# Rebalancing Z peak reductions, DVE rounding slots and the down-weight sign slots around the gate/up phase

A Trainium2 kernel in raw Bass, reviewed for correctness before it was run.

## The reference

~~~python
import numpy as np
import jax
import jax.numpy as jnp
def _softmax(x, axis=-1):
    return jax.nn.softmax(x, axis=axis)
def _gelu(x):
    return jax.nn.gelu(x, approximate=True)
def _silu(x):
    return jax.nn.silu(x)
def _sigmoid(x):
    return jax.nn.sigmoid(x)
def _layernorm(x, axis=-1, eps=1e-05):
    m = jnp.mean(x, axis=axis, keepdims=True)
    v = jnp.var(x, axis=axis, keepdims=True)
    return (x - m) / jnp.sqrt(v + eps)
def _scatter_add(tgt, idx, src, axis=0):
    return tgt.at[idx].add(src)
def _segment_sum(src, seg, n):
    return jax.ops.segment_sum(src, seg, n)
kernel_name = 'mk_flamingo_gated_d1_seqx_r4_b1c8b3'
def setup_inputs(seed: int=0):
    np.random.seed(seed)
    _w = jnp.asarray
    def _rec_inputs():
        import jax
        import jax.numpy as jnp
        _rk = jax.random.key(seed)
        x = 7.22e-05 + 1 * jax.random.normal(jax.random.fold_in(_rk, 1), (16, 128, 512), jnp.float32)
        _lenS = 128 - jax.random.randint(jax.random.fold_in(_rk, 7), (16,), 0, max(1, 128 // 4) + 1, jnp.int32)
        _lenS2 = 128 - jax.random.randint(jax.random.fold_in(_rk, 8), (16,), 0, max(1, 128 // 4) + 1, jnp.int32)
        _ctx_512P = jax.random.normal(jax.random.fold_in(_rk, 11), (16, 16, 128), jnp.float32)
        _ctx_512c = jax.random.dirichlet(jax.random.fold_in(_rk, 511), 0.3 * jnp.ones((16,), jnp.float32), (16, 128))
        _ctx_512t = jnp.einsum('bsk,bkd->bsd', _ctx_512c, _ctx_512P)
        _ctx_512t = _ctx_512t * jax.lax.rsqrt(jnp.mean(jnp.square(_ctx_512t)) + 1e-12) * 0.953939
        ctx_512 = -0.000514642 + 1.00011 * (_ctx_512t + 0.3 * jax.random.normal(jax.random.fold_in(_rk, 611), (16, 128, 128), jnp.float32))
        _g = jax.random.normal(jax.random.fold_in(_rk, 9001), (2, 1), jnp.float32)
        _g = jnp.sign(_g) * jnp.maximum(jnp.abs(_g), 1.0) + (_g == 0) * 1.0
        g_xattn = _g[0]
        g_ffn = _g[1]
        return (x, ctx_512, g_xattn, g_ffn)
    x, ctx_512, g_xattn, g_ffn = _rec_inputs()
    def _L0_xattn_setup():
        import jax, jax.numpy as jnp
        import numpy as np
        import math
        NUM_Q_HEADS = 32
        NUM_KV_HEADS = 8
        key = jax.random.key(seed)
        k1, k2, k3 = jax.random.split(key, 3)
        B, S, E = (2, 512, 512)
        kv_E = NUM_KV_HEADS * (E // NUM_Q_HEADS)
        q = jax.random.normal(k1, (B, S, E), dtype=jnp.float32)
        k = jax.random.normal(k2, (B, S, kv_E), dtype=jnp.float32)
        v = jax.random.normal(k3, (B, S, kv_E), dtype=jnp.float32)
        return {'q': q, 'k': k, 'v': v}
    _L0_xattn_all = _L0_xattn_setup()
    _L0_xattn_in = {k: v for k, v in _L0_xattn_all.items() if k in ()}
    del _L0_xattn_all
    def _L0_ffn_setup():
        import jax, jax.numpy as jnp
        import numpy as np
        EPS = 1e-05
        def fwht(x):
            orig_shape = x.shape
            n = orig_shape[-1]
            x = x.reshape(-1, n)
            h = 1
            while h < n:
                x = x.reshape(-1, n // (2 * h), 2, h)
                a, b = (x[:, :, 0, :], x[:, :, 1, :])
                x = jnp.stack([a + b, a - b], axis=2).reshape(-1, n)
                h *= 2
            return (x * (1.0 / np.sqrt(n))).reshape(orig_shape)
        def act_quant(x):
            scale = 127.0 / jnp.clip(jnp.max(jnp.abs(x), axis=-1, keepdims=True), EPS)
            q = jnp.clip(jnp.round(x * scale), -128.0, 127.0) / scale
            return x + jax.lax.stop_gradient(q - x)
        def weight_quant(w):
            scale = jnp.clip(jnp.mean(jnp.abs(w)), EPS)
            q = jnp.clip(jnp.round(w / scale), -1.0, 1.0) * scale
            return w + jax.lax.stop_gradient(q - w)
        def h_bitlinear(x, w):
            xq = act_quant(fwht(x))
            wq = weight_quant(w)
            return jnp.einsum('bsh,oh->bso', xq, wq)
        key = jax.random.key(seed)
        k1, k2, k3, k4 = jax.random.split(key, 4)
        H, I = (512, 2048)
        B, S = (2, 512)
        hidden_states = jax.random.normal(k1, (B, S, H), dtype=jnp.float32)
        w_gate = jax.random.normal(k2, (I, H), dtype=jnp.float32) * 0.02
        w_up = jax.random.normal(k3, (I, H), dtype=jnp.float32) * 0.02
        w_down = jax.random.normal(k4, (H, I), dtype=jnp.float32) * 0.02
        return {'hidden_states': hidden_states, 'w_gate': w_gate, 'w_up': w_up, 'w_down': w_down}
    _L0_ffn_all = _L0_ffn_setup()
    _L0_ffn_in = {k: v for k, v in _L0_ffn_all.items() if k in ('w_gate', 'w_up', 'w_down')}
    del _L0_ffn_all
    return {'x': x, 'ctx_512': ctx_512, 'g_xattn': g_xattn, 'g_ffn': g_ffn, 'L0_ffn_w_gate': _L0_ffn_in['w_gate'], 'L0_ffn_w_up': _L0_ffn_in['w_up'], 'L0_ffn_w_down': _L0_ffn_in['w_down']}
def reference(x, ctx_512, g_xattn, g_ffn, L0_ffn_w_gate, L0_ffn_w_up, L0_ffn_w_down):
    import jax
    import jax.numpy as jnp
    def _L0_xattn_ref(q, k, v):
        import jax, jax.numpy as jnp
        import numpy as np
        import math
        NUM_Q_HEADS = 32
        NUM_KV_HEADS = 8
        B, S, E = q.shape
        H, KV = (NUM_Q_HEADS, NUM_KV_HEADS)
        D = E // H
        G = H // KV
        scale = math.sqrt(D)
        qh = q.reshape(B, S, KV, G, D).transpose(0, 2, 3, 1, 4)
        kh = k.reshape(B, S, KV, D).transpose(0, 2, 1, 3)
        vh = v.reshape(B, S, KV, D).transpose(0, 2, 1, 3)
        scores = jnp.einsum('bkgsd,bktd->bkgst', qh, kh) / scale
        weights = jax.nn.softmax(scores, axis=-1)
        out = jnp.einsum('bkgst,bktd->bkgsd', weights, vh)
        return out.transpose(0, 3, 1, 2, 4).reshape(B, S, E)
    def _L0_ffn_ref(hidden_states, w_gate, w_up, w_down):
        import jax, jax.numpy as jnp
        import numpy as np
        EPS = 1e-05
        def fwht(x):
            orig_shape = x.shape
            n = orig_shape[-1]
            x = x.reshape(-1, n)
            h = 1
            while h < n:
                x = x.reshape(-1, n // (2 * h), 2, h)
                a, b = (x[:, :, 0, :], x[:, :, 1, :])
                x = jnp.stack([a + b, a - b], axis=2).reshape(-1, n)
                h *= 2
            return (x * (1.0 / np.sqrt(n))).reshape(orig_shape)
        def act_quant(x):
            scale = 127.0 / jnp.clip(jnp.max(jnp.abs(x), axis=-1, keepdims=True), EPS)
            q = jnp.clip(jnp.round(x * scale), -128.0, 127.0) / scale
            return x + jax.lax.stop_gradient(q - x)
        def weight_quant(w):
            scale = jnp.clip(jnp.mean(jnp.abs(w)), EPS)
            q = jnp.clip(jnp.round(w / scale), -1.0, 1.0) * scale
            return w + jax.lax.stop_gradient(q - w)
        def h_bitlinear(x, w):
            xq = act_quant(fwht(x))
            wq = weight_quant(w)
            return jnp.einsum('bsh,oh->bso', xq, wq)
        gate = h_bitlinear(hidden_states, w_gate)
        up = h_bitlinear(hidden_states, w_up)
        return h_bitlinear(jax.nn.silu(gate) * up, w_down)
    x = x + jnp.tanh(g_xattn[0]) * _L0_xattn_ref(_layernorm(x, axis=-1), ctx_512, ctx_512)
    x = x + jnp.tanh(g_ffn[0]) * _L0_ffn_ref(_layernorm(x, axis=-1), L0_ffn_w_gate, L0_ffn_w_up, L0_ffn_w_down)
    return x
_drawn_inputs = setup_inputs
def setup_inputs(seed=0):
    import zlib
    import numpy as np
    out = dict(_drawn_inputs(seed))
    spreads = {}
    factors = {}
    for name, (base, spread) in spreads.items():
        noise = np.random.default_rng([zlib.crc32(name.encode()), seed]).standard_normal(out[name].shape)
        drawn = base * np.exp(spread * noise) if base else spread * noise
        out[name] = jnp.asarray(drawn.astype(out[name].dtype))
    for name, factor in factors.items():
        out[name] = (out[name] * factor).astype(out[name].dtype)
    return out
~~~

## The kernel before

This version passed the check below.

Parts that the change does not touch are left out, as marked.

~~~python
from contextlib import ExitStack
import concourse.bass as bass
from concourse import mybir
F32 = mybir.dt.float32
F32R = mybir.dt.float32r
BF16 = mybir.dt.bfloat16
ALU = mybir.AluOpType
ACT = mybir.ActivationFunctionType
AX_X = mybir.AxisListType.X
P = 128
NB = 16
E = 512
NKV, G, D = 8, 4, 16
NH = NKV * G
HALF = NH // 2
ROWS = 2 * D
SLOT = 32
QUARTERS = 4
LEAD = 7
CHUNK = 4
I = 2048
NC = I // P
NJ = E // P
UB = 4
NU = NB // UB
UT = UB * P
T8 = P // NC
NG = UT // T8
NCH = 12
NGU = 8
GS = 3
CH = 2048
EPS = 1e-5
MAGIC = 12582912.0
C_E = float(E) ** -0.5
C_I = float(I) ** -0.5
QMAX = 127.0
# ... lines 38 to 46 left out
def reach(eng, sem, value):
    if not isinstance(value, int) or value > 0:
        eng.wait_ge(sem, value)
def reach_apart(eng, past, *pairs):
# ... lines 51 to 54 left out
def flamingo_block(nc, x, k_t, v, w, gates, ident, had, had16, g_mask, g_mask_t, t_mask, out):
    with ExitStack() as ctx:
        def sb(name, shape, dt):
            return ctx.enter_context(nc.sbuf_tensor(name, shape, dt))
        sems = {}
        def sem(name):
            if name not in sems:
                sems[name] = ctx.enter_context(nc.semaphore(name))
            return sems[name]
        ps = ctx.enter_context(nc.psum_tensor("ps", [P, 8, 512], F32))
        x_all = sb("x_all", [P, NB, E], F32)
        wst = sb("wst", [P, 25600], F32)
        with nc.sbuf_tensor("reg", [P, 16384], F32) as reg:
            pass
        y_split = nc.sbuf_tensor("y_split", [P, 8, 512], F32R)
# ... lines 70 to 72 left out
        tern = wst[:, 0:NCH * CH // 2].bitcast(BF16)
        tern_gu = tern[:, 0:8 * CH].rearrange("p (k m j o) -> p k m j o", k=NGU, m=2, j=NJ)
        tern_d = tern[:, 8 * CH:12 * CH].rearrange("p (c e) -> p c e", c=NC)
        DOWN_AT = (14336, 15360, 0, 2048, 1024, 4096, 5120, 6144)
        RAW_AT = (0, 1, 2, 3, 4, 5, 6, 11, 12, 13, 14, 15, 7, 8, 9, 10)
        def w_half(h):
            if h >= 2 * NGU:
                return reg[:, DOWN_AT[h - 2 * NGU]:DOWN_AT[h - 2 * NGU] + CH // 2]
            return wst[:, CH // 2 * RAW_AT[h] + 1024:CH // 2 * RAW_AT[h] + 1024 + CH // 2]
        def loaded(eng, h):
            if h < 2 * NGU:
                eng.wait_ge(sem(f"w_in{h // 2}"), 32)
            else:
# ... lines 86 to 110 left out
        X = wst[:, 12288:20480].rearrange("p (g c t) -> p g c t", g=NG, c=NC)
# ... lines 112 to 116 left out
        RING = 4
# ... lines 118 to 120 left out
        Z = reg_rest[:, 4096:12288].rearrange("p (g a) -> p g a", g=NG)
# ... lines 122 to 139 left out
        shift = sb("shift", [P, 2 + UB], F32)
        mhalf = sb("mhalf", [P, 1], F32)
        r_sum = sb("r_sum", [P, 2, HALF], F32)
        tg = sb("tg", [P, 2], F32)
        graw = sb("graw", [P, 2], F32)
        part = sb("part", [P, 2 * NCH], F32)
        wsum = sb("wsum", [P, 3], F32)
        wsc = sb("wsc", [P, 3], F32)
        magics = sb("magics", [P, 2], F32)
        m_magic, p_magic = magics[:, 0:1], magics[:, 1:2]
        w_inv = sb("w_inv", [P, 3], F32)
        wsd_tg = sb("wsd_tg", [P, 1], F32)
        f_max = sb("f_max", [P, 8], F32)
        diag = sb("diag", [P, P], F32)
        q_sc = diag[0:NG, :].rearrange("g (t c) -> g t c", c=NC)
        m8u = sb("m8u", [P, T8], F32)
        q_b = sb("q_b", [P, 512], BF16)
        su = sb("su", [NG, 2, T8], F32)
        mz = sb("mz", [P, NG], F32)
        cz = sb("cz", [NG, 6, T8], F32)
        sel_of = mz[:, 0:2]
        z_sc = sb("z_sc", [P, NG], F32)
        f_sel = sb("f_sel", [P, UB, T8], F32)
        f_toks = sb("f_toks", [P, 2, UB], F32)
        f_tok, f_tok_last = f_toks[:, 0, :], f_toks[:, 1, :]
        C_BANKS = 2
        M_BANK = ps[:, 6, 0:256].bitcast(BF16)
        def row_banks(r):
            return 2 * (r % 3) if r < LEAD else 0
        FIRST_TURN, FIRST_HAD, SECOND_TURN = (0, 3, 6, 9), (2, 5, 8, 11), (6, 9, 12, 15)
        INPUT_PEAK, INPUT_ROUND = {3: 0, 6: 1, 9: 2, 12: 3}, {4: 0, 7: 1, 10: 2, 13: 3}
        PEAKS = {5: 0, 8: 1, 11: 2}
        Y_BANKS, Z_BANKS = (4, 5, 3), (6, 7)
        LAST_DVE, LAST_ACT = (0, 2, 4, 6), (1, 3, 5, 7)
        AHEAD = 11
        KEPT_FILL = {14: (11, 16)}
        LAST_PEAKS = {5: 0, 7: 1, 9: 2, 11: 3, 13: 4, 14: 5}
        KEPT_OUT = {3: 1, 5: 2, 6: 3}
        DOWN_TO, KEPT_TO, LAST_TO = (7, 4, 5, 2), (0, 1, 2, 6), (7, 0, 1, 2)
        ABS_DVE = {b: (3 * b,) for b in range(5)}
        ABS_ACT = {**{b: (3 * b + 1, 3 * b + 2) for b in range(5)}, 5: (15,)}
        SHIFT = {7: (0, 1), 8: (2,), 9: (3, 4), 10: (5,), 11: (6, 7), 12: (8,), 13: (9, 10), 14: (11,), 15: (12, 13)}
        SIGN = {8: (0, 1), 9: (2,), 10: (3, 4), 11: (5,), 12: (6, 7), 13: (8,), 14: (9, 10), 15: (11,)}
        SIGN_LAST = {3: 21, 5: 22, 7: 23}
        SIGN_LATE = {2: 12, 3: 13, 5: 14, 6: 15}
        DOWN_ACT, DOWN_DVE = {0: 16, 1: 18, 4: 20, 5: 22}, {0: 17, 2: 19, 4: 21, 5: 23}
        EARLY_TURN = {7: 0, 9: 1, 11: 2, 13: 3}
        EARLY_HAD = {8: 0, 10: 1, 12: 2, 14: 3}
        EARLY_SECOND = {9: 0, 11: 1, 13: 2, 15: 3}
        MIDDLE = 6
        FIRST_DMA = 5
        SECOND_UNIT = {13: (0, 1), 15: (2, 3)}
        FRONTS = {5: 0, 7: 1, 9: 2, 11: 3}
        G_PLACE = 5
        ROUND_ACT = {9: 0, 11: 1}
        G_BANKS = (0, 2)
        U_BANKS = (1, 3, 6)
        T_BANK = ps[:, 7, :]
        O_BANK = ps[:, 6, :]
        block = ctx.enter_context(nc.Block())
        def attention(step):
            for b in range(17):
                step(b)
        def exists(n):
            return 0 <= n < NB
        def m_count(n):
            return 16 * len(range(FIRST_DMA + (n - FIRST_DMA) % 2, n + 1, 2))
        def m_ready(eng, n):
            if n < FIRST_DMA:
                eng.wait_ge(sem("mt_done"), n + 1)
            else:
                eng.wait_ge(sem(f"m_in{n % 2}"), m_count(n))
        @block.sync
        def _(sp):
            def load_keys(c):
# ... lines 215 to 237 left out
            load_values(1)
            for c in range(NGU):
                for h in (2 * c, 2 * c + 1):
                    sp.dma_start(w_half(h).rearrange("p (j o) -> p j o", j=NJ),
                                 w[:, 0:2 * NJ * I].rearrange("p (m j k o) -> m k p j o", m=2, j=NJ, k=NGU)[h % 2, h // 2]
                                 ).then_inc(sem(f"w_in{c}"), 16)
            load_down(16)
# ... lines 245 to 282 left out
            def turn(u, p, q2, q=q_z):
                if u < NU - 1 and p < 2:
                    sp.wait_ge(sem("rounded_act"), 2 * u + p + 1)
                elif u < NU - 1:
# ... lines 287 to 311 left out
        def _(pool):
# ... lines 313 to 381 left out
            def shift_weights(h):
                m = h % 2 if h < 2 * NGU else 2
                if h == 0 or h == 2 * NGU:
                    pool.wait_ge(sem("inv_done"), 1 + h // (2 * NGU))
                pool.tensor_scalar(w_half(h), w_half(h), w_inv[:, m:m + 1], MAGIC, ALU.mult, ALU.add
                                   ).then_inc(sem("shifted"), 1)
# ... lines 388 to 444 left out
            def front(u, tb):
                n, h, xo = Index(u.reg, UB * u.const + tb, UB), E // 2, x_turn[tb % 2]
                if u.reg is None and n.const == UB:
                    pool.wait_ge(sem("abs_act"), 11 + 4)
                reach(pool, sem("f_ap"), n.times(1, 1))
# ... lines 450 to 457 left out
                pool.tensor_tensor(x4[:, :, 1, :], b4[:, :, 0, :], b4[:, :, 1, :], ALU.subtract).then_inc(sem("f_b2"), 1)
            for h in range(14, 2 * NGU):
                shift_weights(h)
            front_scales(Index(None, 1))
            front(Index(None, 1), 0)
            for h in range(2 * NGU, 2 * NCH):
                shift_weights(h)
            def scale(u):
# ... lines 466 to 480 left out
        def _(pe):
# ... lines 482 to 491 left out
            def quarter(b, j):
# ... lines 493 to 508 left out
                if exists(n):
# ... lines 510 to 514 left out
                    for m, i in enumerate(other):
# ... lines 516 to 521 left out
                        last.then_inc(sem("rows_done"), 1)
                if exists(b) and c > 0:
                    if j == 0:
                        m_ready(pe, b)
# ... lines 526 to 528 left out
            def weigh(n, kvh):
                if not exists(n):
                    return
                if kvh == 0 and n % CHUNK == 0:
                    pe.wait_ge(sem("v_set"), n // CHUNK + 1)
                pe.wait_ge(sem("exp_done"), QUARTERS * n + 2 * kvh + 2)
                reach(pe, sem("oev_done"), 2 * n + kvh)
                if kvh == 0 and exists(n + 3):
                    pe.wait_ge(sem("qt_done"), n + 4)
                if kvh == 1 and n + 1 < FIRST_DMA:
                    pe.wait_ge(sem("mt_done"), n + 2)
                if kvh == 1 and n == MIDDLE:
                    pe.wait_ge(sem("wsum_done"), 1)
                for l in range(4):
# ... lines 543 to 545 left out
            def turn_out(n, kvh):
# ... lines 547 to 549 left out
                reach(pe, sem("fin_done"), 2 * n + kvh)
                if kvh == 0 and n + 1 in EARLY_HAD:
                    pe.wait_ge(sem("f_hc"), EARLY_HAD[n + 1] + 1)
                if kvh == 1 and n + 1 in EARLY_SECOND:
                    pe.wait_ge(sem("f_sg"), EARLY_SECOND[n + 1] + 1)
                if kvh == 0 and n + 1 in EARLY_TURN:
                    pe.wait_ge(sem("f_xt"), EARLY_TURN[n + 1] + 1)
                for g in range(G):
                    last = pe.transpose(T_BANK[:, P * g:P * g + P], o_t[kvh][:, P * g:P * g + P], ident_f[:, :])
                last.then_inc(sem("to_done"), 1)
            def partial_sums():
                pe.wait_ge(sem("oev_done"), 2 * MIDDLE + 1)
                pe.wait_ge(sem("abs_act"), 11)
                pe.wait_ge(sem("abs_dve"), 5)
                pe.matmul(O_BANK[:, 256:256 + 2 * NGU], ones_f[:, :], part[:, 0:2 * NGU], start=True, stop=True
                          ).then_inc(sem("psum_done"), 1)
            def turn_max(n):
# ... lines 567 to 637 left out
            def down_sum():
                pe.wait_ge(sem("fin_done"), 2 * NB)
                pe.wait_ge(sem("abs_act"), 11 + 4)
                pe.wait_ge(sem("abs_dve"), 5 + 4)
                pe.matmul(T_BANK[:, 0:8], ones_f[:, :], part[:, 2 * NGU:2 * NCH], start=True, stop=True).then_inc(sem("wsum_pe"), 1)
            def first_turn(n, tb):
                reach(pe, sem("f_b2"), n.times(2, 2))
# ... lines 645 to 648 left out
            def first_had(n, bank=1):
                reach(pe, sem("f_xt"), n.times(1, 1))
                reach(pe, sem("f_qf"), n.times(1, 0 if bank == 1 and (n.reg is not None or n.const >= UB) else -1))
                for j in range(NJ):
                    last = pe.matmul(ps[:, bank, P * j:P * j + P], xn_t[:, P * j:P * j + P], had_f[:, :],
                                     start=True, stop=True)
                last.then_inc(sem("f_h"), 1)
            def second_turn(n, tb):
                reach(pe, sem("f_dg"), n.times(2, 2))
                reach(pe, sem("f_sg"), n.times(1))
                if tb == 0:
                    reach(pe, sem("f_su"), n.times(1) if n.reg is None and n.const == 0 else
                          (n.const // UB if n.reg is None else n.reg + n.const // UB))
                pe.matmul(ps[:, 2, 256:256 + P], ones_f[:, :], diag[:, :], start=True, stop=True)
# ... lines 663 to 685 left out
            def quantise_input(u, step):
                for tb in range(UB):
# ... lines 688 to 691 left out
                    if step == SECOND_TURN[tb]:
                        second_turn(batch(u, tb), tb)
            def rows(u, chain, ob, m, name, banks, used):
                n = len(banks)
                if ob >= n:
                    pe.wait_ge(sem(used), u.times(NC, ob + 1 - n))
                elif chain is not None and banks[ob] > 5:
                    pe.wait_ge(sem("z_out"), chain.times(16, 16))
                for j in range(NJ):
                    last = pe.matmul(ps[:, banks[ob % n], :], tern_gu[:, ob // 2, m, j, P * (ob % 2):P * (ob % 2) + P],
                                     q1_t[:, j, :], start=(j == 0), stop=(j == NJ - 1))
                last.then_inc(sem(name), 1)
            def gate_up(u, chain=None, first=False):
                for tb in range(UB):
                    reach(pe, sem(f"q1_in{tb}"), u.times(16, 16))
                for ob in range(NC):
                    if ob == 1:
                        reach(pe, sem("f_sg"), u.times(UB, UB))
                        if not first:
                            reach(pe, sem("f_su"), u.times(1, 1))
                    if first and ob == 1:
                        weigh(NB - 1, 1)
                        turn_out(NB - 1, 0)
                    if first and ob == 2:
                        pe.wait_ge(sem("oev_done"), 2 * NB)
                        turn_out(NB - 1, 1)
                        pe.wait_ge(sem("exp_done"), QUARTERS * NB)
                        early_groups()
                    if first and ob == 8:
                        down_sum()
                    if first and ob % 2 == 0:
                        pe.wait_ge(sem("signed"), ob + 2)
                    if ob < NC - 1:
                        rows(u, chain, ob, 0, "g_done", G_BANKS, "gs_done")
                    if chain is not None and ob == 7:
                        chain_back(chain)
                    if ob == NC - 2:
                        rows(u, chain, NC - 1, 0, "g_done", G_BANKS, "gs_done")
                    rows(u, chain, ob, 1, "u_done", U_BANKS, "h_done")
                    if chain is not None and ob == 4:
                        reach_apart(pe, sem("ones_set"),
                                    (sem("mz_done"), chain.times(8, 8)),
                                    (sem("y_low"), chain.times(16, 16)))
                        pe.transpose(ps[0:NG, 4, 0:P], mz[:, :], ident_f[:, :]).then_inc(sem("c_t1"), 1)
            def chain_back(u):
                reach_apart(pe, sem("ones_set"), (sem("c_qs"), u.times(2, 2)))
                pe.transpose(ps[:, 5, 0:NG], diag[0:NG, :], ident_f[0:NG, 0:NG])
                for tb in range(UB):
                    last = pe.matmul(ps[:, 5, NG + T8 * tb:NG + T8 * tb + T8], gmt[:, tb, :], cz[:, 4, :],
                                     start=True, stop=True)
                last.then_inc(sem("c_t2"), 1)
            def transform(u, nxt):
                reach(pe, sem("h_done"), u.times(NC, NC))
                for s in range(18):
                    if s < 16:
                        if s > 2:
                            pe.wait_ge(sem("y_low"), u.times(16, s - 2))
                        for k in range(4):
                            last = pe.matmul(ps[:, Y_BANKS[s % 3], P * k:P * k + P],
                                             X[:, 4 * s + k, :, :].rearrange("p c t -> p (c t)"), had_f[:, :],
                                             start=True, stop=True)
                        last.then_inc(sem("a2_done"), 1)
                    if s > 1:
                        z = s - 2
                        reach(pe, sem("y_low"), u.times(16, z + 1))
                        if z > 1:
                            pe.wait_ge(sem("z_out"), u.times(16, z - 1))
                        elif z == 0:
                            pe.wait_ge(sem("had16_set"), 1)
                            pe.wait_ge(sem("su_kept"), u.times(1, 1))
                        pe.matmul(ps[:, Z_BANKS[z % 2], :], had16_r[:, :], y_high[z % RING],
                                  start=True, stop=False)
                        pe.matmul(ps[:, Z_BANKS[z % 2], :], had16_r[:, :], y_low[z % RING],
                                  start=False, stop=True).then_inc(sem("b2_done"), 1)
                        if nxt is None and z in KEPT_FILL:
                            project_kept(0, *KEPT_FILL[z])
                    if nxt is not None:
# ... lines 769 to 782 left out
                    product(DOWN_TO[tb], tb, q2_t, 0, NC).then_inc(sem("d_done"), 1)
                reach(pe, sem("out_done"), u.times(UB, UB - 1))
            def project_kept(tb, first=0, end=NC):
                pe.wait_ge(sem(f"turned{tb}"), 32 * (NU - 1))
                last = product(KEPT_TO[tb], tb, q2_kept, first, end)
                if end == NC:
                    last.then_inc(sem("d_done"), 1)
            def project_last(u):
                for tb in range(UB):
                    pe.wait_ge(sem(f"turned{tb}"), 32 * NU)
                    if tb == 0:
                        pe.wait_ge(sem("z_out"), 16 * NU)
                    else:
                        pe.wait_ge(sem("out_done"), UB * (NU - 2) + tb)
                    product(LAST_TO[tb], tb, q2_last, 0, NC).then_inc(sem("d_done"), 1)
            pe.wait_ge(sem("exp_done"), QUARTERS * NB - 1)
            pe.wait_ge(sem("max_done"), 2 * QUARTERS * NB)
            gate_up(Index(None, 0), first=True)
            pe.wait_ge(sem("fin_done"), 2 * NB)
            pe.wait_ge(sem("f_su"), 1)
            with pe.Fori(0, NU - 2) as i:
                transform(Index(i, 0), Index(i, 1))
                gate_up(Index(i, 1), Index(i, 0))
                project(Index(i, 0))
            kept_u, last_u = Index(None, NU - 2), Index(None, NU - 1)
            transform(kept_u, last_u)
            gate_up(last_u, kept_u)
            pe.wait_ge(sem("gs_done"), last_u.times(NC, NC - 1))
            project_kept(0, 0, AHEAD)
            transform(last_u, None)
            project_kept(1, 0, 3)
            pe.wait_ge(sem("mz_done"), last_u.times(8, 9))
            pe.wait_ge(sem("y_low"), last_u.times(16, 16))
            pe.transpose(ps[0:NG, 4, 0:P], mz[:, :], ident_f[:, :]).then_inc(sem("c_t1"), 1)
            project_kept(1, 3, 12)
            chain_back(last_u)
            project_kept(1, 12, NC)
            project_kept(2)
            pe.wait_ge(sem("z_out"), 16 * NU - 1)
            project_kept(3)
            project_last(last_u)
        @block.scalar
        def _(act):
            act.dma_start(x_all[:, 1, :], x[1]).then_inc(sem("x_one"), 16)
            act.wait_ge(sem("ones_set"), 1)
            act.copy(q_b[:, 0:1], ones_f[:, 0:1]).then_inc(sem("woken"), 1)
            act.wait_ge(sem("ident_in"), 16)
            act.dma_start(x_all[:, 2:4, :], x[2:4].rearrange("b t e -> t b e")).then_inc(sem("x_in0"), 16)
            act.copy(ident_b[:, :], ident_f[:, :]).then_inc(sem("identb_set"), 1)
            def exp(n, j):
                if not exists(n):
                    return
                c = QUARTERS * n + j
                act.wait_ge(sem("cols_done"), c + 1)
                reach(act, sem("pv_done"), 2 * n + j // 2 - 1)
                bank = C_BANKS + 2 * (j % 2)
                act.activation(probs[:, 2 * j:2 * j + 2, :], ps[:, bank:bank + 2, :], ACT.Exp,
                               scale=D ** -0.5).then_inc(sem("exp_done"), 1)
            def copy_out(n, kvh):
                if not exists(n):
                    return
                act.wait_ge(sem("pv_done"), 2 * n + kvh + 1)
                reach(act, sem("to_done"), 2 * n + kvh - 1)
# ... lines 846 to 865 left out
            absolute.count = 0
            def sign(h):
                act.wait_ge(sem("shifted"), h + 1)
                reach(act, sem("signed"), h // 2 if h < 2 * NGU else h // 2 + 5)
                act.activation(t_half(h), w_half(h), ACT.Sign, bias=m_magic[:, :]).then_inc(sem("signed"), 1)
            def normalise_q(n):
# ... lines 872 to 886 left out
            def step(b):
# ... lines 888 to 898 left out
                for h in SIGN.get(b, ())[0:1]:
                    sign(h)
                exp(b, 2)
                copy_out(b, 0)
# ... lines 903 to 908 left out
                for h in SIGN.get(b, ())[1:]:
                    sign(h)
                if b == 6:
                    round_had16()
# ... lines 913 to 951 left out
            def input_pieces(u, s):
                for tb in range(UB):
# ... lines 954 to 957 left out
                    if s == SECOND_TURN[tb]:
                        feed_second(batch(u, tb), tb)
            def rounding(u, p):
                z = Z[:, 8 * p:8 * p + 8, :]
                reach(act, sem("z_scaled"), u.times(8, p + 1))
                act.activation(z, z, ACT.Identity, bias=p_magic[:, :]).then_inc(sem("lifted"), 1)
                reach(act, sem("lifted"), u.times(2, p + 1))
                act.activation(q_z[:, 8 * p:8 * p + 8, :], z, ACT.Identity, bias=m_magic[:, :]).then_inc(sem("rounded_act"), 1)
            def evacuate(u, nxt):
                for s in range(18):
                    if s < 16:
                        reach(act, sem("a2_done"), u.times(16, s + 1))
                        if nxt is None and s < 2:
                            act.wait_ge(sem(f"turned{s}"), 32 * (NU - 1))
                        if s >= RING:
                            act.wait_ge(sem("b2_done"), u.times(16, s - RING + 1))
                        act.copy(y_high[s % RING], ps[:, Y_BANKS[s % 3], :]).then_inc(sem("y_out"), 1)
                    if s > 1:
                        z = s - 2
                        reach(act, sem("b2_done"), u.times(16, z + 1))
                        if nxt is None:
                            if z < 4:
                                act.wait_ge(sem("rounded_act"), 2 * (NU - 2) + z // 2 + 1)
                            else:
                                act.wait_ge(sem("rounded"), 6 * (NU - 2) + z // 2 - 1)
                        act.copy(Z[:, 4 * z:4 * z + 4, :].rearrange("p g a -> p (g a)"),
                                 ps[:, Z_BANKS[z % 2], :]).then_inc(sem("z_out"), 1)
                    if nxt is not None:
                        input_pieces(nxt, s)
            for ob in range(NC):
                silu(Index(None, 0), ob)
                if ob == 6:
                    apply(Index(None, 1), 0)
                if ob in DOWN_ACT:
                    absolute(DOWN_ACT[ob])
                if ob in SIGN_LATE:
                    sign(SIGN_LATE[ob])
                if 10 <= ob < 15:
                    sign(2 * NGU + ob - 10)
            for u in range(NU - 2):
                evacuate(Index(None, u), Index(None, u + 1))
                for ob in range(NC):
                    silu(Index(None, u + 1), ob)
                    if ob in ROUND_ACT:
                        rounding(Index(None, u), ROUND_ACT[ob])
                    if u == 0 and ob in SIGN_LAST:
                        sign(SIGN_LAST[ob])
                apply(Index(None, u + 2), 0)
                act.wait_ge(sem("d_done"), UB * (u + 1))
            kept_u, last_u = Index(None, NU - 2), Index(None, NU - 1)
            evacuate(kept_u, last_u)
            for ob in range(NC):
                silu(last_u, ob)
                if ob in ROUND_ACT:
                    rounding(kept_u, ROUND_ACT[ob])
            evacuate(last_u, None)
            act.wait_ge(sem("c_sc"), NU)
            for p in LAST_ACT:
                for g in range(8 * p, 8 * p + 8):
                    last = act.activation(Z[:, g, :], Z[:, g, :], ACT.Copy, scale=z_sc[:, g:g + 1])
                last.then_inc(sem("last_act"), 1)
        @block.vector
        def _(dve):
            dve.memset(kpad[0][:, :, :, :], 0.0).then_inc(sem("k_zero"), 1)
            dve.memset(kpad[1][:, :, :, :], 0.0).then_inc(sem("k_zero"), 1)
            def selectors():
                dve.wait_ge(sem("ident_in"), 16)
                strips = ident_f.rearrange("p (i s) -> p i s", i=4)
                for a in range(2):
                    dve.tensor_reduce(sel_of[:, a:a + 1], strips[:, :, 3 * a:3 * a + 3], mybir.AxisListType.XY, ALU.add
# ... lines 1028 to 1041 left out
            def statistics_q(n):
# ... lines 1043 to 1046 left out
                elif n == 1:
                    dve.wait_ge(sem("x_one"), 16)
                elif n == 2 or n % 4 == 0:
                    dve.wait_ge(sem(f"x_in{n // 4}"), 16)
                par = n % 2
# ... lines 1052 to 1128 left out
            def middle():
                dve.wait_ge(sem("psum_done"), 1)
                dve.tensor_reduce(wsum[:, 0:2], O_BANK[:, 256:256 + 2 * NGU].rearrange("p (c m) -> p m c", m=2),
                                  AX_X, ALU.add).then_inc(sem("wsum_done"), 1)
                dve.wait_ge(sem("wsum_done"), 1)
# ... lines 1134 to 1148 left out
            def front_statistics(u, tb):
                n = batch(u, tb)
                if tb == 0:
                    if u.reg is None and u.const == 1:
                        dve.wait_ge(sem("f_sh"), UB)
                    else:
# ... lines 1155 to 1162 left out
                dve.wait_ge(sem("f_c"), n.times(4, 2))
                dve.reciprocal(f_max[:, 2:3], f_max[:, 1:2]).then_inc(sem("f_c"), 1)
                dve.tensor_scalar(f_max[:, 4:6], wsc[:, 0:2], f_max[:, 1:2], C_E, ALU.mult, ALU.mult
                                  ).then_inc(sem("f_c"), 1)
                dve.wait_ge(sem("f_c"), n.times(4, 4))
                dve.tensor_scalar(q_int, ps[:, bank, :], f_max[:, 2:3], MAGIC, ALU.mult, ALU.add
                                  ).then_inc(sem("f_qf"), 1)
            def input_round(u, tb):
                n = batch(u, tb)
                dve.wait_ge(sem("f_qf"), n.times(1, 1))
                reach(dve, sem("f_t2"), n.times(1))
                reach(dve, sem(f"q1_in{(tb - 1) % UB}"), u.times(16, 16 if tb > 0 else 0))
                dve.tensor_scalar(q_b[:, :], q_int, MAGIC, None, ALU.subtract).then_inc(sem("f_qb"), 1)
                dve.tensor_scalar(diag[:, :], ident_f[:, :], f_max[:, 4:5], None, ALU.mult).then_inc(sem("f_dg"), 1)
                dve.tensor_scalar(m8u[:, :], t8m[:, :], f_max[:, 5:6], None, ALU.mult).then_inc(sem("f_dg"), 1)
            def input_scales(n):
                reach(dve, sem("f_t2"), n.times(1, 1))
                reach(dve, sem("f_sg"), n.times(1, 1))
                dve.tensor_reduce(su[:, 0, :], ps[0:NG, 2, 384:384 + UB * T8].rearrange("g (b t) -> g t b", b=UB),
                                  AX_X, ALU.add).then_inc(sem("f_su"), 1)
            def low(u, s):
                reach(dve, sem("y_out"), u.times(16, s + 1))
                dve.tensor_tensor(y_low[s % RING], ps[:, Y_BANKS[s % 3], :], y_high[s % RING].bitcast(F32), ALU.subtract
                                  ).then_inc(sem("y_low"), 1)
            def split_and_inputs(prev, u):
                for s in range(16):
                    low(prev, s)
                    if s in INPUT_PEAK:
                        input_peak(batch(u, INPUT_PEAK[s]))
                    if s in INPUT_ROUND:
                        input_round(u, INPUT_ROUND[s])
                    if s in PEAKS:
                        peak(prev, PEAKS[s])
                input_scales(batch(u, UB - 1))
                peak(prev, 3)
                peak(prev, 4)
            def gate(u, ob):
                reach(dve, sem("g_done"), u.times(NC, ob + 1))
                reach(dve, sem("h_done"), u.times(NC, ob + 1 - GS))
                dve.tensor_tensor(gs[ob % GS], ps[:, G_BANKS[ob % 2], :], s_row, ALU.mult).then_inc(sem("gs_done"), 1)
            def hidden(u, ob):
                reach(dve, sem("silu_done"), u.times(NC, ob + 1))
                reach(dve, sem("u_done"), u.times(NC, ob + 1))
                dve.tensor_tensor(X[:, :, ob, :], ps[:, U_BANKS[ob % 3], :].rearrange("p (g t) -> p g t", g=NG),
                                  gs[ob % GS].rearrange("p (g t) -> p g t", g=NG), ALU.mult).then_inc(sem("h_done"), 1)
            def keep_scales(u):
                dve.wait_ge(sem("f_su"), u.times(1, 1))
                dve.tensor_copy(su[:, 1, :], su[:, 0, :]).then_inc(sem("su_kept"), 1)
                dve.wait_ge(sem("su_kept"), u.times(1, 1))
            def peak(u, q):
                peak_of(u, 8 * q, 8 * q + 8)
            def peak_of(u, g0, g1):
                reach(dve, sem("z_out"), u.times(16, g1 // 4))
                dve.tensor_reduce(mz[:, g0:g1], Z[:, g0:g1, :], AX_X, ALU.max,
                                  apply_absolute_value=True).then_inc(sem("mz_done"), 1)
            def chain(u):
                c = sem("c_step")
                dve.wait_ge(sem("c_t1"), u.times(1, 1))
                dve.tensor_reduce(cz[:, 0, :], ps[0:NG, 4, 0:P].rearrange("g (t c) -> g t c", c=NC), AX_X, ALU.max
                                  ).then_inc(c, 1)
                dve.wait_ge(c, u.times(4, 1))
                dve.tensor_tensor(cz[:, 1, :], cz[:, 0, :], su[:, 1, :], ALU.mult).then_inc(c, 1)
                dve.wait_ge(c, u.times(4, 2))
# ... lines 1226 to 1233 left out
            def chain_end(u, f_tok=f_tok):
# ... lines 1235 to 1239 left out
                dve.tensor_reduce(f_tok[:, :], f_sel[:, :, :], AX_X, ALU.add).then_inc(sem("c_f"), 1)
            def rounding(u, p, q=q_z):
                dve.wait_ge(sem("z_scaled"), u.times(8, p + 1))
                dve.tensor_scalar(q[:, 8 * p:8 * p + 8, :], Z[:, 8 * p:8 * p + 8, :], MAGIC, MAGIC,
# ... lines 1244 to 1258 left out
            maximum(1, 1)
            statistics_q(3)
            maximum(1, 2)
            for b in range(NB):
                step(b)
            def gates_and_chain(u, prev, more=False):
                reach(dve, sem("a2_done"), u.times(16))
                for ob in range(NC):
                    gate(u, ob)
                    if ob == 1 and prev is None:
                        dve.wait_ge(sem("signed"), 12)
                    if prev is not None and ob == 7:
                        chain_end(prev)
                    if ob > 0:
                        hidden(u, ob - 1)
                    if prev is None:
                        if ob in DOWN_DVE:
                            absolute(DOWN_DVE[ob])
                        if ob == 0:
                            finish(NB - 1, 0)
                        if ob == 1:
                            finish(NB - 1, 1)
                            dve.wait_ge(sem("gm_done"), 1)
                            dve.tensor_copy(su[:, 0, :], ps[0:NG, G_PLACE, 0:T8]).then_inc(sem("f_su"), 1)
                        if ob == 8:
                            down_scale()
                    else:
                        if ob < 3:
                            peak(prev, 5 + ob)
                        if ob == 5:
                            chain(prev)
                        if 12 <= ob < 14:
                            rounding(prev, ob - 10)
                        if more and ob >= 14:
                            rounding(prev, ob - 10)
                hidden(u, NC - 1)
            gates_and_chain(Index(None, 0), None)
            dve.wait_ge(sem("x1_done0"), NB)
            dve.wait_ge(sem("x1_done1"), NB)
            with dve.Fori(0, NU - 2) as i:
                keep_scales(Index(i, 0))
                split_and_inputs(Index(i, 0), Index(i, 1))
                gates_and_chain(Index(i, 1), Index(i, 0), more=True)
                rounding(Index(i, 0), 6)
                rounding(Index(i, 0), 7)
                for tb in range(UB):
                    front_statistics(Index(i, 2), tb)
                dve.wait_ge(sem("c_f"), Index(i, 0).times(1, 1))
                for tb in range(UB):
                    output(Index(i, 0), tb)
            kept_u, u = Index(None, NU - 2), Index(None, NU - 1)
            keep_scales(kept_u)
            split_and_inputs(kept_u, u)
            gates_and_chain(u, kept_u)
            keep_scales(u)
            for s in range(16):
                low(u, s)
                if s < 4:
                    rounding(kept_u, s + 4, q_kept)
                if s in LAST_PEAKS:
                    peak(u, LAST_PEAKS[s])
            peak(u, 6)
            peak_of(u, 56, 60)
            peak_of(u, 60, 64)
            for tb in range(UB):
                dve.wait_ge(sem(f"turned{tb}"), 32 * (NU - 1))
            chain(u)
            dve.wait_ge(sem("c_f"), NU - 1)
            output(kept_u, 0, f_tok, KEPT_TO)
            chain_end(u, f_tok_last)
            dve.wait_ge(sem("c_sc"), NU)
            for p in range(8):
                z = Z[:, 8 * p:8 * p + 8, :]
                if p in LAST_ACT:
                    dve.wait_ge(sem("last_act"), LAST_ACT.index(p) + 1)
                else:
# ... lines 1335 to 1361 left out
def kernel(**inputs):
# ... lines 1363 to 1388 left out
    args = [nc.dram_tensor(n, a.shape, mybir.dt.from_np(a.dtype), kind="ExternalInput").ap()
            for n, a in arrays.items()]
    out = nc.dram_tensor("out", (NB, P, E), F32, kind="ExternalOutput").ap()
# ... lines 1392 to 1395 left out
~~~

## The change

The change smooths VectorE and ScalarE work around the Hadamard evacuation and the gate/up loop. The first Z peak is split into two four-group reductions, so VectorE can start at step 2; `mz_done` therefore counts nine per unit, and both TensorE waits follow. VectorE's rounding pieces move one or more slots later. One ScalarE sign pass moves from slot 14 to slot 15 of the first unit, so that it no longer delays the last silu.

~~~diff
--- before.py
+++ after.py
@@ -167,9 +167,9 @@
         def row_banks(r):
             return 2 * (r % 3) if r < LEAD else 0
         FIRST_TURN, FIRST_HAD, SECOND_TURN = (0, 3, 6, 9), (2, 5, 8, 11), (6, 9, 12, 15)
         INPUT_PEAK, INPUT_ROUND = {3: 0, 6: 1, 9: 2, 12: 3}, {4: 0, 7: 1, 10: 2, 13: 3}
-        PEAKS = {5: 0, 8: 1, 11: 2}
+        HALF_PEAKS, PEAKS = {2: 0, 5: 1}, {8: 1, 11: 2}
         Y_BANKS, Z_BANKS = (4, 5, 3), (6, 7)
         LAST_DVE, LAST_ACT = (0, 2, 4, 6), (1, 3, 5, 7)
         AHEAD = 11
         KEPT_FILL = {14: (11, 16)}
@@ -179,8 +179,9 @@
         ABS_DVE = {b: (3 * b,) for b in range(5)}
         ABS_ACT = {**{b: (3 * b + 1, 3 * b + 2) for b in range(5)}, 5: (15,)}
         SHIFT = {7: (0, 1), 8: (2,), 9: (3, 4), 10: (5,), 11: (6, 7), 12: (8,), 13: (9, 10), 14: (11,), 15: (12, 13)}
         SIGN = {8: (0, 1), 9: (2,), 10: (3, 4), 11: (5,), 12: (6, 7), 13: (8,), 14: (9, 10), 15: (11,)}
+        SIGN_END = {10: 0, 11: 1, 12: 2, 13: 3, 15: 4}
         SIGN_LAST = {3: 21, 5: 22, 7: 23}
         SIGN_LATE = {2: 12, 3: 13, 5: 14, 6: 15}
         DOWN_ACT, DOWN_DVE = {0: 16, 1: 18, 4: 20, 5: 22}, {0: 17, 2: 19, 4: 21, 5: 23}
         EARLY_TURN = {7: 0, 9: 1, 11: 2, 13: 3}
@@ -729,9 +730,9 @@
                         rows(u, chain, NC - 1, 0, "g_done", G_BANKS, "gs_done")
                     rows(u, chain, ob, 1, "u_done", U_BANKS, "h_done")
                     if chain is not None and ob == 4:
                         reach_apart(pe, sem("ones_set"),
-                                    (sem("mz_done"), chain.times(8, 8)),
+                                    (sem("mz_done"), chain.times(9, 9)),
                                     (sem("y_low"), chain.times(16, 16)))
                         pe.transpose(ps[0:NG, 4, 0:P], mz[:, :], ident_f[:, :]).then_inc(sem("c_t1"), 1)
             def chain_back(u):
                 reach_apart(pe, sem("ones_set"), (sem("c_qs"), u.times(2, 2)))
@@ -810,9 +811,9 @@
             pe.wait_ge(sem("gs_done"), last_u.times(NC, NC - 1))
             project_kept(0, 0, AHEAD)
             transform(last_u, None)
             project_kept(1, 0, 3)
-            pe.wait_ge(sem("mz_done"), last_u.times(8, 9))
+            pe.wait_ge(sem("mz_done"), last_u.times(9, 9))
             pe.wait_ge(sem("y_low"), last_u.times(16, 16))
             pe.transpose(ps[0:NG, 4, 0:P], mz[:, :], ident_f[:, :]).then_inc(sem("c_t1"), 1)
             project_kept(1, 3, 12)
             chain_back(last_u)
@@ -991,10 +992,10 @@
                 if ob in DOWN_ACT:
                     absolute(DOWN_ACT[ob])
                 if ob in SIGN_LATE:
                     sign(SIGN_LATE[ob])
-                if 10 <= ob < 15:
-                    sign(2 * NGU + ob - 10)
+                if ob in SIGN_END:
+                    sign(2 * NGU + SIGN_END[ob])
             for u in range(NU - 2):
                 evacuate(Index(None, u), Index(None, u + 1))
                 for ob in range(NC):
                     silu(Index(None, u + 1), ob)
@@ -1190,8 +1191,10 @@
                     if s in INPUT_PEAK:
                         input_peak(batch(u, INPUT_PEAK[s]))
                     if s in INPUT_ROUND:
                         input_round(u, INPUT_ROUND[s])
+                    if s in HALF_PEAKS:
+                        peak_of(prev, 4 * HALF_PEAKS[s], 4 * HALF_PEAKS[s] + 4)
                     if s in PEAKS:
                         peak(prev, PEAKS[s])
                 input_scales(batch(u, UB - 1))
                 peak(prev, 3)
@@ -1286,22 +1289,20 @@
                         if ob < 3:
                             peak(prev, 5 + ob)
                         if ob == 5:
                             chain(prev)
-                        if 12 <= ob < 14:
-                            rounding(prev, ob - 10)
-                        if more and ob >= 14:
-                            rounding(prev, ob - 10)
+                        if 13 <= ob < 15 or more and ob == 15:
+                            rounding(prev, ob - 11)
                 hidden(u, NC - 1)
             gates_and_chain(Index(None, 0), None)
             dve.wait_ge(sem("x1_done0"), NB)
             dve.wait_ge(sem("x1_done1"), NB)
             with dve.Fori(0, NU - 2) as i:
                 keep_scales(Index(i, 0))
                 split_and_inputs(Index(i, 0), Index(i, 1))
                 gates_and_chain(Index(i, 1), Index(i, 0), more=True)
-                rounding(Index(i, 0), 6)
-                rounding(Index(i, 0), 7)
+                for p in range(5, 8):
+                    rounding(Index(i, 0), p)
                 for tb in range(UB):
                     front_statistics(Index(i, 2), tb)
                 dve.wait_ge(sem("c_f"), Index(i, 0).times(1, 1))
                 for tb in range(UB):
~~~

## The check

The check is the build for the chip, then a run in the instruction-level simulator with its race detector on. The run must end, and the outputs must be finite and agree with the reference within bounds. The ways it can end:

A. it passes
B. a data race: two accesses to the same memory (SBUF, PSUM or DRAM) that nothing orders, a PSUM bank conflict among them
C. a semaphore race: a wait that different increments can meet, or an increment or clear that is not ordered with a wait and can change what the wait sees
D. deadlock or hang: instructions wait on each other for ever, whether the build finds the cycle, the simulator stops, or the run times out
E. NaN or inf turns up in an output or on the way
F. wrong values: finite, but they differ from the reference by more than the check allows
G. a read of memory that was never written or still holds another tile's data, or an access out of bounds
H. the build refuses the kernel: no space, an operand or instruction that the hardware rules do not allow, or a check of the builder such as low-precision accumulation
I. the chip stops the program with an error

## The review, before the run

**`mz_done` counts.** The loop units and the kept unit now post two half peaks, pieces 1 and 2, pieces 3 and 4, and pieces 5 to 7. That is 2+2+2+3 = 9. The last unit posts six `LAST_PEAKS`, piece 6 and two halves, also 9. `chain.times(9, 9)` and `last_u.times(9, 9)` = 36 match 4×9. Groups 0–63 are all covered. Safe.

**The peak at step 2.** It waits for `z_out` ≥ 16u+1.
- ScalarE writes that piece in its own step 2, after `b2_done` ≥ 16u+1.
- - TensorE's first b2 needs `y_low` ≥ 16u+1 and `su_kept`, both earlier than this point on VectorE, and `had16_set`, which ScalarE posts during attention.
- `low(prev, 2)` already forces ScalarE and TensorE through steps 0 and 1, so no new cycle appears.
- - After unit 0, `mz` columns 0–3 were last read by the previous unit's transpose, and `chain` waited on `c_t1`. Safe.

**`rounded` counts.** In the loop, slots 13, 14 and 15 give p = 2, 3, 4, then p = 5, 6, 7 follow: six. For the kept unit, p = 2, 3 come in the slots, then 4–7 into `q_kept`: six. The waits `6 * (NU - 2) + z // 2 - 1` still fit. Precedence in `13 <= ob < 15 or more and ob == 15` is as wanted. Only later work consumes these pieces. Safe.

**Sign order and counts.** Halves 16–20 remain in order, and 21–23 follow in unit 0. `sign(20)` waits for `signed` ≥ 15, already met. TensorE's gate/up needs at most 16 signs, reached at slot 6. `t_half(20)` is wst words 10240–10751, over raw half 14, which is already signed. Safe.

**Raw half 20 against the y ring: the doubtful place.** `DOWN_AT[4]` puts raw half 20 at `reg[:, 1024:2048]`. `reg` is released at once and `y_split` [P, 8, 512] is allocated next, so it very probably occupies `reg` words 0–4095. Half 20 then lies under y slots 2 and 3. With highs first, these are `y_high[2]` and `y_high[3]`; interleaved, they are `y_high[1]` and `y_low[1]`. Either way ScalarE's `act.copy(y_high[s % RING], ...)` in unit 0 overwrites bytes that `sign(20)` reads.

Before the change, `sign(20)` preceded `silu(15)`. The order ran through `silu_done` 16, `hidden(0, 15)`, `h_done` 16, TensorE's `transform`, `a2_done`, then the copy. Now the sign follows `silu(15)`, so that chain no longer includes its completion.

What remains before the copy at step 2 is `a2_done` ≥ 3. TensorE issues the a2 matmuls for s = 0, 1, 2 with no `y_low` wait, because the wait is under `if s > 2`. None of the visible waits on that path follows `sign(20)`. The first `a2_done` count that does is 4, through `y_low` 1 and `y_out` 1. `s >= RING` delays the `b2_done` wait to step 4. The visible part of `evacuate` has no wait on `signed`.

So only ScalarE issue order separates the read from the write. This kernel does not rely on that elsewhere. `gate` waits on VectorE's own `h_done` before reusing `gs`. `sign` waits on its own `signed` before writing over raw halves. `evacuate` waits on ScalarE's own `rounded_act` before rewriting Z. A detector that wants a semaphore between pipelined instructions of one engine would report this write-after-read.

`y_low` is covered, since `low` waits on `y_out`, which comes after the sign. Halves 16–19 stay ahead of `silu(15)` and are covered.

**Numerics, shapes, banks.** A max over two halves writes the same columns as one over eight groups. No PSUM bank assignment changes.

**Least trust:** `SIGN_END` `15: 4` against the first `y_high` copies. The remaining doubt is whether the detector reports same-engine write-after-read, and the elided `y_high` layout.

A 0.38, B 0.51, C 0.03, D 0.03, E 0.005, F 0.02, G 0.01, H 0.01, I 0.005.

Forecast: B.

## The result

The version failed with a data race.

~~~text
RaceCondition: Single-core race (core 0)
WRITE(y_split) without proper synchronization with prior op READ(reg) which is Activation instruction #192, but this WRITE is only synchronized with Activation instructions through #191.
Prior Instruction I-4253 : ACT Activation wait:S[signed]>=15 out=[dt.bfloat16@wst_set+20480:[[51200, 128], [1, 1024]]] in=[dt.float32@reg_set+1024:[[16384, 128], [1, 1024]], dt.float32@magics_set:[[2, 128], [1, 1]], 1, 0] func=ActivationFunctionType.Sign  update:S[signed]++1
Current Instruction I-4263 : ACT TensorCopy wait:S[a2_done]>=2 out=[dt.float32r@y_split_set+1024:[[4096, 128], [1, 512]]] in=[dt.float32@ps_set+2560:[[4096, 128], [1, 512]]]  update:S[y_out]++1
~~~

## The repair

A later version passed the same check. Against the failing version:

~~~diff
--- before.py
+++ after.py
@@ -989,18 +989,19 @@
                 silu(Index(None, 0), ob)
                 if ob == 6:
                     apply(Index(None, 1), 0)
                 if ob in DOWN_ACT:
                     absolute(DOWN_ACT[ob])
                 if ob in SIGN_LATE:
                     sign(SIGN_LATE[ob])
                 if ob in SIGN_END:
                     sign(2 * NGU + SIGN_END[ob])
+            act.wait_ge(sem("signed"), 2 * NCH - len(SIGN_LAST))
             for u in range(NU - 2):
                 evacuate(Index(None, u), Index(None, u + 1))
                 for ob in range(NC):
                     silu(Index(None, u + 1), ob)
                     if ob in ROUND_ACT:
                         rounding(Index(None, u), ROUND_ACT[ob])
                     if u == 0 and ob in SIGN_LAST:
                         sign(SIGN_LAST[ob])
                 apply(Index(None, u + 2), 0)
~~~

## Why

**The fault.** Half 20 of the weights is signed one slot later than before: `SIGN_END = {10: 0, 11: 1, 12: 2, 13: 3, 15: 4}` moves `sign(2 * NGU + 4)` from slot 14 to slot 15. The call stands after `silu(Index(None, 0), ob)`, so it now follows the last silu of the first unit.

**The shared bytes.** `sign(20)` reads `w_half(20)`, which is `reg` from `DOWN_AT[4]` = 1024, 1024 words long. `y_split` is allocated over the released `reg`. The tool shows the write at `y_split_set+1024`, 512 words long, with `wait:S[a2_done]>=2`. That wait is `a2_done` ≥ s + 1 with s = 1 in unit 0, so the write is `act.copy(y_high[s % RING], ...)` into `y_high[1]`. It covers words 1024–1535, inside the half still being read. `y_high[0]` does not touch those words, so the copy of step 0 raises nothing. The read matches as well: `S[signed]>=15` is `h // 2 + 5` for h = 20, and output offset 20480 in bf16 is wst word 10240.

**The order before.** With the sign in slot 14, `silu(15)` followed it on ScalarE. VectorE's `hidden` waits for `silu_done` 16 and posts `h_done` 16. TensorE's `transform` waits for that with `reach(pe, sem("h_done"), u.times(NC, NC))` and posts `a2_done`, on which the copy waits. A completed silu stood after the sign, and the chain carried the sign's completion with it.

**The order after.** The same chain reaches only as far as `silu(15)`. No visible wait on the path to `a2_done` 2 asks for `signed` 21:
- TensorE's first gate/up asks for at most 16 (`ob + 2` at ob = 14).
- VectorE asks for 12.
- `sign(20)` itself asks for 15.
- Steps 0 and 1 of `transform` have no `y_low` wait, and `evacuate` has no `b2_done` wait before the `y_high` copies of those steps.

So the write is known to follow ScalarE instruction #191 but not #192. That #191 is the last silu is an inference from the code order, because the body of `silu` is left out.

**The repair.** One line does it: `act.wait_ge(sem("signed"), 2 * NCH - len(SIGN_LAST))`, which is 24 − 3 = 21. ScalarE has issued exactly 21 signs there: 12 from `SIGN`, 4 from `SIGN_LATE` and 5 from `SIGN_END`. Halves 21–23 come later, so 21 can be met only when `sign(20)` has completed. It cannot deadlock, since that sign stands earlier in the same stream. The wait precedes every `evacuate`, so every `y_high` write is ordered after the read. This adds the missing order and is a cure, not a way round the check.

The `HALF_PEAKS` split, the ninefold `mz_done` waits and the moved rounding slots have no part in the fault: neither the reported pair nor the chain through `silu_done` 16, `h_done` 16 and `a2_done` uses them. Moving the sign back to slot 14 while keeping the rest should also work by the old chain (not run).

## On a chip

Nothing shown settles harm on a chip. The skill's ScalarE page says back-to-back ACTIVATEs overlap by about 93 ns, and its VectorE page measures stale same-engine read-after-write, but no page measures a same-engine write-after-read on ScalarE. By the code, the copy of step 0 and a round trip through VectorE and TensorE stand between the last silu and this write, so the 1024-element read would most likely be over and the checker objects to an order that is only likely.

## The review in hindsight

The review was right about the place and the letter. The deciding step was to lay `DOWN_AT[4]` over `y_split` and then ask what the semaphore chain still guarantees: "Now the sign follows `silu(15)`, so that chain no longer includes its completion." It confirmed this by listing the waits before the copy and finding none that follows `sign(20)`.

One detail is off. It allowed for two layouts of `y_split` but worked the waits only for "the copy at step 2" with `a2_done` ≥ 3. The layout that holds is the interleaved one, where the first overlapping copy is `y_high[1]` at step 1 with `a2_done` ≥ 2. The conclusion does not change, because step 1 has even fewer waits before it.

Its doubt whether the detector reports a write-after-read on one engine is settled: it does.

## What to carry to other kernels

When an instruction is moved past the one whose semaphore the rest of the kernel waits on, list what that semaphore used to cover and check whether the moved instruction still has a completion wait before its operands are overwritten. Do this for reads as well as writes, and for buffers that share an address under different names, such as a raw-weight area released and allocated again. Issue order on one engine did not count as ordering for the race detector here; a wait on the engine's own completion count did.
